# A change to a kernel

A Trainium2 kernel in Tile. Each change is traced through the code before it is run; then its result is given, and at the end why.

## The inputs

From the reference program:

~~~python
kernel_name = 'mk_conv_seq_d2_conv_nchw128_22acc5'
~~~

The reference program's inputs, by name, type and shape:

~~~text
x: float32 [4, 128, 128, 128]
L0_conv_mlp_w1: float32 [256, 128]
L0_conv_mlp_b1: float32 [256]
L0_conv_mlp_w2: float32 [128, 256]
L0_conv_mlp_b2: float32 [128]
L0_conv_in_proj_w: float32 [512, 128]
L0_conv_conv_w: float32 [256, 1, 4]
L0_conv_conv_b: float32 [256]
L0_conv_x_proj_w: float32 [40, 256]
L0_conv_dt_proj_w: float32 [256, 8]
L0_conv_dt_proj_b: float32 [256]
L0_conv_A_log: float32 [256, 16]
L0_conv_D: float32 [256]
L0_conv_out_proj_w: float32 [128, 256]
L0_conv_gn_w: float32 [128]
L0_conv_gn_b: float32 [128]
L1_conv_gn_gamma: float32 [256]
L1_conv_gn_beta: float32 [256]
L1_conv_agg_w: float32 [128, 256]
L1_conv_agg_b: float32 [128]
L1_conv_wg_w: float32 [4, 128]
L1_conv_wg_b: float32 [4]
L1_conv_filt_w: float32 [4, 128, 128, 65, 2]
L1_conv_residual_weight: float32 []
~~~

## The kernel

This version passes the check below.

~~~python
from collections import defaultdict
from contextlib import ExitStack
from functools import partial
from types import SimpleNamespace
import concourse.bass as bass
import concourse.tile as tile
from concourse import mybir
from concourse._compat import with_exitstack
F32 = mybir.dt.float32
AF = mybir.ActivationFunctionType
ALU = mybir.AluOpType
AX = mybir.AxisListType
PSUM = bass.MemoryType.PSUM
DRAM = bass.MemoryType.DRAM
P = 128
T = 512
DG = 32
SQ = 4
NP = 16
CC = 8
EPS = 1e-5
@with_exitstack
def kernel_body(ctx: ExitStack, tc: tile.TileContext, a: dict, out: bass.AP):
    nc = tc.nc
    x = a["x"]
    B, C, H, W = x.shape
    L = H * W
    NCH = L // T
    DI = a["mlp_w1T"].shape[1]
    NH = DI // P
    NS = (a["x_wT"].shape[1] - a["dt_wT"].shape[0]) // 2
    NG = NS // SQ
    ND = P // DG
    R = a["dt_wT"].shape[0]
    NX = R + 2 * NS
    KC = a["conv_wT"].shape[0]
    HALO = KC - 1
    WF = W // 2 + 1
    NF = a["wg_wT"].shape[1]
    cpool = ctx.enter_context(tc.tile_pool(name="const", bufs=1))
    dpool = ctx.enter_context(tc.tile_pool(name="dram", bufs=1, space=DRAM))
    loads = [0]
    def const(name, shape, src):
        t = cpool.tile(shape, F32, tag=name, name=name)
        eng = (nc.sync, nc.scalar)[loads[0] % 2]
        loads[0] += 1
        eng.dma_start(out=t, in_=src)
        return t
    def col(name):
        n = a[name].shape[0] // P
        return const(name, [P, n], a[name].rearrange("(j p) -> p j", p=P))
    w1 = const("w1", [P, DI], a["mlp_w1T"])
    b1 = col("mlp_b1")
    w2 = const("w2", [P, NH, C], a["mlp_w2T"].rearrange("(j p) c -> p j c", p=P))
    b2 = col("mlp_b2")
    win = const("win", [P, 2 * DI], a["in_wT"])
    cb = col("conv_b")
    wx = const("wx", [P, NH, NX], a["x_wT"].rearrange("(j p) r -> p j r", p=P))
    wdt = const("wdt", [R, DI], a["dt_wT"])
    bdt = col("dt_b")
    alog = const("alog", [P, NH * NG * ND], a["alog_q"])
    sel = const("sel", [P, DG], a["c_sel"])
    dvec = col("D")
    wo = const("wo", [P, NH, C], a["out_wT"].rearrange("(j p) c -> p j c", p=P))
    gnw = col("gn_w")
    gnb = col("gn_b")
    ident = const("ident", [P, P], a["c_ident"])
    g0 = const("g0", [P, P], a["c_g0"])
    g1 = const("g1", [P, P], a["c_g1"])
    gam = col("gn_gamma")
    bet = col("gn_beta")
    wagg = const("wagg", [P, 2, C], a["agg_wT"].rearrange("(j p) o -> p j o", p=P))
    bagg = col("agg_b")
    wwg = const("wwg", [P, NF], a["wg_wT"])
    bwg = const("bwg", [P, NF], a["wg_b"].partition_broadcast(P))
    resw = const("resw", [P, 1], a["residual_weight"].partition_broadcast(P))
    eps = cpool.tile([P, 1], F32, tag="eps", name="eps")
    nc.vector.memset(eps, EPS)
    ones = cpool.tile([P, P], F32, tag="ones", name="ones")
    nc.vector.memset(ones, 1.0)
    amat = cpool.tile([P, NH * NG * ND], F32, tag="amat", name="amat")
    nc.scalar.activation(amat, alog, AF.Exp)
    nc.vector.tensor_scalar_mul(amat, amat, -1.0)
    diag = cpool.tile([P, NH, P], F32, tag="diag", name="diag")
    for j in range(NH):
        nc.vector.tensor_scalar_mul(diag[:, j, :], ident, dvec[:, j : j + 1])
    wck = cpool.tile([P, KC, DI], F32, tag="wck", name="wck")
    with tc.tile_pool(name="taps", bufs=1) as taps:
        cwb = taps.tile([P, KC, DI], F32, tag="cwb", name="cwb")
        nc.sync.dma_start(out=cwb, in_=a["conv_wT"].partition_broadcast(P))
        for t in range(KC):
            nc.vector.tensor_mul(wck[:, t, :], win[:, 0:DI], cwb[:, t, :])
    weff0 = cpool.tile([P, C], F32, tag="weff0", name="weff0")
    nc.vector.tensor_scalar_mul(weff0, wagg[:, 0, :], gam[:, 0:1])
    nc.vector.scalar_tensor_tensor(weff0, wagg[:, 1, :], gam[:, 1:2], weff0, ALU.mult, ALU.add)
    bias0 = cpool.tile([P, 1], F32, tag="bias0", name="bias0")
    wts = [cpool.tile([P, NF], F32, tag=f"wts{b}", name=f"wts{b}") for b in range(B)]
    x1 = [dpool.tile([C, H, W], F32, tag=f"x1_{b}", name=f"x1_{b}") for b in range(B)]
    x1flat = [t.rearrange("c h w -> c (h w)") for t in x1]
    xflat = x.rearrange("b c h w -> b c (h w)")
    shared = SimpleNamespace(**{k: v for k, v in locals().items() if k not in ("ctx", "tc")})
    block0(tc, shared)
    block1(tc, shared)
def block0(tc, s):
    nc, B, NCH, NH, NS, NG, ND, R, NX, KC, HALO, C, L, NF, DI = (
        s.nc, s.B, s.NCH, s.NH, s.NS, s.NG, s.ND, s.R, s.NX, s.KC, s.HALO, s.C, s.L, s.NF, s.DI,
    )
    NT = T // P
    with ExitStack() as ctx:
        def pool(name, bufs, **kw):
            return ctx.enter_context(tc.tile_pool(name=name, bufs=bufs, **kw))
        p1 = pool("p1", 1)
        p2 = pool("p2", 2)
        hpool = pool("hb", 4)
        tiny = pool("tiny", 2)
        dbc = pool("dbc", 2, space=DRAM)
        dob = pool("dob", 2, space=DRAM)
        psp = pool("psp", 2, space=PSUM)
        psy = pool("psy", 1, space=PSUM)
        pst = pool("pst", 1, space=PSUM)
        psd = pool("psd", 2, space=PSUM)
        def psum(n):
            return psp.tile([P, T], F32, tag="pp", name=f"pp_{n}")
        pb0 = psum("bias0")
        for j in range(2):
            nc.tensor.matmul(pb0[:, 0:1], s.wagg[:, j, :], s.bet[:, j : j + 1], start=j == 0, stop=j == 1)
        nc.vector.tensor_add(s.bias0, pb0[:, 0:1], s.bagg)
        st = {}
        stats = {}
        outs = {}
        def replicated(ap):
            return ap.rearrange("d (o t) -> o d t", o=1).to_broadcast([SQ, DG, T])
        def pre(k):
            b, i = divmod(k, NCH)
            d = st[k] = {}
            ps = {}
            def load():
                xt = d["xt"] = p1.tile([P, T], F32, tag="xt", name=f"xt_{k}")
                nc.sync.dma_start(out=xt, in_=s.xflat[b, :, i * T : (i + 1) * T])
            def h1_mm():
                for j in range(NH):
                    ps["h", j] = psum(f"h1_{k}_{j}")
                    nc.tensor.matmul(ps["h", j], s.w1[:, j * P : (j + 1) * P], d["xt"], start=True, stop=True)
            def h1_act():
                d["h1"] = p1.tile([P, NH, T], F32, tag="h1", name=f"h1_{k}")
                for j in range(NH):
                    nc.scalar.activation(d["h1"][:, j, :], ps["h", j], AF.Relu, bias=s.b1[:, j : j + 1])
            def xm_mm():
                ps["xm"] = psum(f"xm_{k}")
                for j in range(NH):
                    nc.tensor.matmul(ps["xm"], s.w2[:, j, :], d["h1"][:, j, :], start=j == 0, stop=j == NH - 1)
            def xm_act():
                xm = d["xm"] = p2.tile([P, HALO + T], F32, tag="xm", name=f"xm_{k}")
                if i == 0:
                    nc.vector.memset(xm[:, 0:HALO], 0.0)
                else:
                    nc.scalar.copy(xm[:, 0:HALO], st[k - 1]["xm"][:, T : T + HALO])
                nc.scalar.activation(xm[:, HALO:], ps["xm"], AF.Identity, bias=s.b2)
            def z_mm():
                for j in range(NH):
                    ps["z", j] = psum(f"z_{k}_{j}")
                    w = s.win[:, DI + j * P : DI + (j + 1) * P]
                    nc.tensor.matmul(ps["z", j], w, d["xm"][:, HALO:], start=True, stop=True)
            def z_act():
                d["zs"] = p2.tile([P, NH, T], F32, tag="zs", name=f"zs_{k}", bufs=3)
                for j in range(NH):
                    nc.scalar.copy(d["zs"][:, j, :], ps["z", j])
            def cv_mm(j):
                ps["cv", j] = psum(f"cv_{k}_{j}")
                for t in range(KC):
                    w = s.wck[:, t, j * P : (j + 1) * P]
                    nc.tensor.matmul(ps["cv", j], w, d["xm"][:, t : t + T], start=t == 0, stop=t == KC - 1)
            def silu_act():
                u = d["u"] = p2.tile([P, NH, T], F32, tag="u", name=f"u_{k}")
                for j in range(NH):
                    nc.scalar.activation(u[:, j, :], ps["cv", j], AF.Silu, bias=s.cb[:, j : j + 1])
                nc.scalar.activation(d["zs"], d["zs"], AF.Silu)
            def xd_mm():
                ps["xd"] = psum(f"xd_{k}")
                for j in range(NH):
                    nc.tensor.matmul(
                        ps["xd"][0:NX, :], s.wx[:, j, :], d["u"][:, j, :], start=j == 0, stop=j == NH - 1
                    )
            def xd_act():
                xd = d["xd"] = p2.tile([NX, T], F32, tag="xd", name=f"xd_{k}")
                nc.scalar.copy(xd, ps["xd"][0:NX, :])
                bc = d["bc"] = dbc.tile([2, NS, T], F32, tag="bc", name=f"bc_{k}")
                nc.sync.dma_start(out=bc.rearrange("q s t -> (q s) t"), in_=xd[R:NX, :])
            def bc_load():
                for q, tag in enumerate("BC"):
                    t = d[tag] = p2.tile([P, NG - 1 + q, T], F32, tag=f"r{tag}", name=f"r{tag}_{k}")
                    for g in range(1 - q, NG):
                        rows = d["bc"][q, g * SQ : (g + 1) * SQ, :].rearrange("s (o t) -> s o t", o=1)
                        nc.sync.dma_start(out=t[:, g - 1 + q, :], in_=rows.to_broadcast([SQ, DG, T]))
            def dt_mm():
                for j in range(NH):
                    ps["dt", j] = psum(f"dt_{k}_{j}")
                    nc.tensor.matmul(
                        ps["dt", j], s.wdt[:, j * P : (j + 1) * P], d["xd"][0:R, :], start=True, stop=True
                    )
            def dt_act():
                delta = d["dn"] = p1.tile([P, NH, T], F32, tag="delta", name=f"delta_{k}")
                d["dd"] = dbc.tile([2, DI, T], F32, tag="dd", name=f"dd_{k}")
                for j in range(NH):
                    nc.scalar.activation(delta[:, j, :], ps["dt", j], AF.Softplus, bias=s.bdt[:, j : j + 1])
                for j in range(NH):
                    nc.sync.dma_start(out=d["dd"][0, j * P : (j + 1) * P, :], in_=delta[:, j, :])
            def xd_turn():
                ps["xt"] = turned(f"xdt_{k}")
                for t in range(NT):
                    nc.tensor.transpose(ps["xt"][:, t, 0:NX], d["xd"][:, t * P : (t + 1) * P], s.ident[0:NX, 0:NX])
            def xd_turn_act():
                d["xdt"] = p1.tile([P, NT, NX], F32, tag="xdt", name=f"xdt_{k}")
                nc.scalar.copy(d["xdt"], ps["xt"][:, :, 0:NX])
            def du_turn(h):
                ps["dut"] = turned(f"dut_{k}_{h}")
                for t in range(2):
                    for j in range(NH):
                        at = (2 * h + t) * P
                        nc.tensor.transpose(
                            ps["dut"][:, 2 * t + j, :], d["dn"][:, j, at : at + P], s.ident
                        )
            def bt_act(h, n0, n1):
                if h == n0 == 0:
                    d["bt"] = p2.tile([P, NT, NH * ND, SQ, DG], F32, tag="bt", name=f"bt_{k}")
                for n in range(n0, n1):
                    t, q = divmod(n, SQ)
                    src = ps["dut"][:, 2 * t : 2 * t + 2, :].rearrange("p j (g d) -> p (j g) d", d=DG)
                    nc.scalar.activation(
                        d["bt"][:, 2 * h + t, :, q, :], src, AF.Copy, scale=d["xdt"][:, 2 * h + t, R + q : R + q + 1]
                    )
            def du_pool(j):
                du = d["dn"][:, j, :]
                nc.gpsimd.tensor_tensor(du, du, d["u"][:, j, :], ALU.mult)
                nc.sync.dma_start(out=d["dd"][1, j * P : (j + 1) * P, :], in_=du)
            def rep_load(j):
                for q, tag in enumerate(("delta", "du")):
                    t = d[tag, j] = p2.tile([P, ND, T], F32, tag=f"r{tag}", name=f"r{tag}_{k}_{j}")
                    for g in range(ND):
                        r = j * P + g * DG
                        nc.sync.dma_start(out=t[:, g, :], in_=replicated(d["dd"][q, r : r + DG, :]))
            return [
                (-9, "pe", load), (-7, "pe", h1_mm), (-6, "act", h1_act), (-5, "pe", xm_mm), (-4, "act", xm_act),
                (-3, "pe", z_mm), (-2, "act", z_act), (-1, "pe", partial(cv_mm, 0)), (0, "pe", partial(cv_mm, 1)),
                (2, "act", silu_act), (3, "pe", xd_mm), (4, "act", xd_act), (5, "pe", dt_mm), (5, "act", bc_load),
                (6, "act", dt_act), (7, "pool", partial(du_pool, 0)), (8, "pool", partial(du_pool, 1)),
                (9, "act", partial(rep_load, 0)), (16, "pe", partial(rep_load, 1)),
                (5, "pe", xd_turn), (5, "act", xd_turn_act), (9, "pe", partial(du_turn, 0)),
                (9, "act", partial(bt_act, 0, 0, 2)), (10, "act", partial(bt_act, 0, 2, 4)),
                (11, "act", partial(bt_act, 0, 4, 8)), (12, "pe", partial(du_turn, 1)),
                (12, "act", partial(bt_act, 1, 0, 2)), (13, "act", partial(bt_act, 1, 2, 6)),
                (14, "act", partial(bt_act, 1, 6, 8)),
            ]
        def turned(n):
            return pst.tile([P, NT, P], F32, tag="pt", name=f"pt_{n}")
        def place(r, p):
            return (p - r) % ND
        def dbu(u):
            k, r = divmod(u, NH * NG)
            j, r = divmod(r, NG)
            d = st[k]
            hb = d["hb", j, r] = hpool.tile([P, ND, T], F32, tag="hb", name=f"hb_{k}_{j}_{r}")
            p = 1
            while p < NG:
                m = place(r, p)
                n = min(NG - p, ND - m)
                nc.gpsimd.tensor_tensor(
                    hb[:, p : p + n, :], d["du", j][:, m : m + n, :], d["B"][:, p - 1 : p - 1 + n, :], ALU.mult
                )
                p += n
        def pair(n):
            k, r = divmod(n, NP)
            u, p = divmod(r, ND // 2)
            j, r = divmod(u, NG)
            return k, j, r, 2 * p
        def dbu_turn(n):
            k, j, r, p = pair(n)
            d = st[k]
            ps = d["ps", j, r, p] = psd.tile([P, 2, T], F32, tag="da", name=f"ps_{k}_{j}_{r}_{p}")
            if p == 0:
                for t in range(NT):
                    src = d["bt"][:, t, j * ND + place(r, 0), :, :].rearrange("p s d -> p (s d)")
                    nc.tensor.transpose(ps[:, 0, t * P : (t + 1) * P], src, s.ident)
        def exps(n):
            k, j, r, p = pair(n)
            d = st[k]
            for q in range(2):
                m = place(r, p + q)
                if p + q:
                    da = d["ps", j, r, p][:, q, :]
                else:
                    da = d["da0"] = p2.tile([P, T], F32, tag="da", name=f"da_{k}_{j}_{r}")
                c = (j * NG + p + q) * ND + m
                nc.scalar.activation(da, d["delta", j][:, m, :], AF.Exp, scale=s.amat[:, c : c + 1])
        def scans(n):
            k, j, r, p = pair(n)
            d = st[k]
            hb = d["hb", j, r][:, p : p + 2, :]
            ps = d.pop(("ps", j, r, p))
            dve = p > 0 and not (k % 2 and j == 1 and r == 2)
            last = d["last", j, r, p] = tiny.tile([P, 2], F32, tag=f"st{j}_{r}_{p}", name=f"st_{k}_{j}_{r}_{p}")
            h = ps if dve else p2.tile([P, 2, T], F32, tag="h", name=f"h_{k}_{j}_{r}_{p}")
            for q in range(2):
                da, b = (ps, hb[:, q, :]) if p + q else (d.pop("da0"), ps[:, q, :])
                da = da[:, q, :] if p + q else da
                init = 0.0 if k % NCH == 0 else st[k - 1]["last", j, r, p][:, q : q + 1]
                nc.vector.tensor_tensor_scan(h[:, q, :], da, b, init, ALU.mult, ALU.add)
            eng = nc.vector if dve else nc.gpsimd
            eng.tensor_tensor(hb, h, d["C"][:, p : p + 2, :], ALU.mult)
            nc.scalar.copy(last, h[:, :, T - 1])
        def sums(u):
            k, r = divmod(u, NH * NG)
            j, r = divmod(r, NG)
            d = st[k]
            if r == 0:
                y = d["y", j] = psy.tile([P, T], F32, tag="y", name=f"y_{k}_{j}")
                nc.tensor.matmul(y, s.diag[:, j, :], d["u"][:, j, :], start=True, stop=False)
            y = d["y", j]
            for p in range(ND):
                m = place(r, p)
                nc.tensor.matmul(
                    y[m * DG : (m + 1) * DG, :], s.sel, d["hb", j, r][:, p, :], start=False, stop=r == NG - 1
                )
        def post(k):
            b, i = divmod(k, NCH)
            d = st[k]
            def gate(j):
                nc.vector.tensor_mul(d["zs"][:, j, :], d["zs"][:, j, :], d["y", j])
            def o_mm():
                d["po"] = psum(f"o_{k}")
                for j in range(NH):
                    nc.tensor.matmul(d["po"], s.wo[:, j, :], d["zs"][:, j, :], start=j == 0, stop=j == NH - 1)
            def o_act():
                if i == 0:
                    stats[b] = tiny.tile([P, NCH, 6], F32, tag="stats", name=f"stats_{b}")
                    outs[b] = dob.tile([C, L], F32, tag="ob", name=f"ob_{b}")
                d["o"] = p2.tile([P, T], F32, tag="o", name=f"o_{k}", bufs=3)
                nc.scalar.copy(d["o"], d["po"])
                nc.sync.dma_start(out=outs[b][:, i * T : (i + 1) * T], in_=d["o"])
            def o_stats():
                nc.vector.bn_stats(stats[b][:, i, :], d["o"])
                st.pop(k - 1, None)
            return [
                (26, "gate", partial(gate, 0)), (34, "gate", partial(gate, 1)), (35, "pe", o_mm), (36, "act", o_act),
                (50, "dve", o_stats),
            ]
        def group_norm(b, mat, which, stat, at, then):
            g = {}
            def small(n, m=1):
                g[n] = tiny.tile([P, m], F32, tag=n, name=f"{n}_{which}_{b}")
                return g[n]
            def aggregate():
                nc.vector.bn_aggr(small("mv", 2), stat().rearrange("p n q -> p (n q)"))
            def mean_mm():
                ps = g["ps"] = psum(f"gm_{which}_{b}")
                nc.tensor.matmul(ps[:, 0:1], mat, g["mv"][:, 0:1], start=True, stop=True)
            def spread_act():
                mv = g["mv"]
                nc.scalar.copy(small("mean"), g["ps"][:, 0:1])
                q = small("q")
                nc.scalar.activation(q, mv[:, 0:1], AF.Square, scale=-1.0, bias=g["mean"])
                nc.scalar.activation(q, q, AF.Identity, bias=mv[:, 1:2])
            def var_mm():
                ps = g["ps"] = psum(f"gv_{which}_{b}")
                nc.tensor.matmul(ps[:, 0:1], mat, g["q"], start=True, stop=True)
            def root_act():
                nc.scalar.activation(small("rstd"), g["ps"][:, 0:1], AF.Sqrt, bias=s.eps)
            def invert():
                nc.vector.reciprocal(g["rstd"], g["rstd"])
                then(g["mean"], g["rstd"])
            return [
                (at, "dve", aggregate), (at, "end", mean_mm), (at + 1, "act", spread_act), (at + 3, "pe", var_mm),
                (at + 3, "act", root_act), (at + 3, "dve", invert),
            ]
        def finish(b):
            g = {}
            def start(mean, rstd):
                for n in ("scale", "bias"):
                    g[n] = tiny.tile([P, 1], F32, tag=n, name=f"{n}_{b}")
                nc.scalar.activation(g["scale"], s.gnw, AF.Identity, scale=rstd)
                nc.scalar.activation(g["bias"], mean, AF.Identity, scale=g["scale"])
                nc.scalar.activation(g["bias"], g["bias"], AF.Identity, scale=-1.0, bias=s.gnb)
                g["stat"] = tiny.tile([P, NCH, 6], F32, tag="stats1", name=f"stats1_{b}")
            def norm_load(i):
                xr = g["x", i] = p2.tile([P, T], F32, tag="xr", name=f"xr_{b}_{i}")
                o = g["o", i] = p2.tile([P, T], F32, tag="o", name=f"of_{b}_{i}", bufs=3)
                nc.sync.dma_start(out=xr, in_=s.xflat[b, :, i * T : (i + 1) * T])
                nc.sync.dma_start(out=o, in_=outs[b][:, i * T : (i + 1) * T])
            def norm_act(i):
                nc.scalar.activation(g["o", i], g["o", i], AF.Silu, bias=g["bias"], scale=g["scale"])
            def norm_mm(i):
                g["px", i] = psum(f"xr_{b}_{i}")
                nc.tensor.matmul(g["px", i], s.ident, g.pop(("x", i)), start=True, stop=True)
            def norm_dve(i):
                o = g.pop(("o", i))
                nc.vector.tensor_add(o, o, g.pop(("px", i)))
                nc.vector.bn_stats(g["stat"][:, i, :], o)
                nc.sync.dma_start(out=s.x1flat[b][:, i * T : (i + 1) * T], in_=o)
            def middle(mean, rstd):
                g["mean"] = mean
                g["weff"] = tiny.tile([P, C], F32, tag="weff", name=f"weff_{b}")
                nc.scalar.activation(g["weff"], s.weff0, AF.Identity, scale=rstd)
                g["acc"] = tiny.tile([P, NCH], F32, tag="acc", name=f"acc_{b}")
            def bias_mm():
                g["ps"] = psum(f"bv_{b}")
                nc.tensor.matmul(g["ps"][:, 0:1], g["weff"], g["mean"], start=True, stop=True)
            def bias_act():
                g["bv"] = tiny.tile([P, 1], F32, tag="bv", name=f"bv_{b}")
                nc.scalar.activation(g["bv"], g["ps"][:, 0:1], AF.Identity, scale=-1.0, bias=s.bias0)
            def agg_load(i):
                x1 = g["x1", i] = p2.tile([P, T], F32, tag="xr", name=f"x1_{b}_{i}")
                nc.sync.dma_start(out=x1, in_=s.x1flat[b][:, i * T : (i + 1) * T])
            def agg_mm(i):
                ps = g["pa", i] = psum(f"agg_{b}_{i}")
                nc.tensor.matmul(ps, g["weff"], g.pop(("x1", i)), start=True, stop=True)
            def agg_act(i):
                ps = g.pop(("pa", i))
                nc.scalar.activation(ps, ps, AF.Relu, bias=g["bv"], accum_out=g["acc"][:, i : i + 1])
            def pool_dve():
                g["pooled"] = tiny.tile([P, 1], F32, tag="pooled", name=f"pooled_{b}")
                nc.vector.reduce_sum(g["pooled"], g["acc"], axis=AX.X)
            def pool_act():
                g["pbc"] = tiny.tile([P, P], F32, tag="pbc", name=f"pbc_{b}")
                nc.scalar.activation(g["pbc"], s.ones, AF.Identity, scale=g["pooled"])
            def logits_mm():
                g["ps"] = psum(f"lg_{b}")
                nc.tensor.matmul(g["ps"][:, 0:NF], g["pbc"], s.wwg, start=True, stop=True)
            def logits_dve():
                lg = g["lg"] = tiny.tile([P, NF], F32, tag="lg", name=f"lg_{b}")
                mx = g["mx"] = tiny.tile([P, 1], F32, tag="mx", name=f"mx_{b}")
                nc.vector.scalar_tensor_tensor(lg, g["ps"][:, 0:NF], 1.0 / L, s.bwg, ALU.mult, ALU.add)
                nc.vector.reduce_max(mx, lg, axis=AX.X)
            def softmax_act():
                mx, lg = g["mx"], g["lg"]
                nc.scalar.mul(mx, mx, -1.0)
                total = g["total"] = tiny.tile([P, 1], F32, tag="total", name=f"total_{b}")
                nc.scalar.activation(lg, lg, AF.Exp, bias=mx, accum_out=total)
            def softmax_dve():
                nc.vector.reciprocal(g["total"], g["total"])
            def weights_act():
                nc.scalar.activation(s.wts[b], g["lg"], AF.Identity, scale=g["total"])
            todo = group_norm(b, s.g0, 0, lambda: stats[b], NP + 7, start)
            for i in range(NCH):
                c = (2 + i // 2) * NP
                r = i % 2
                todo += [
                    (c - 3 + r, "pe", partial(norm_load, i)), (c + 2, "act", partial(norm_act, i)),
                    (c + 7, "pe", partial(norm_mm, i)), (c + 8, "gate", partial(norm_dve, i)),
                ]
            c += NP
            todo += group_norm(b, s.g1, 1, lambda: g["stat"], c - 8, middle)
            todo += [(c - 4, "pe", bias_mm), (c - 4, "act", bias_act)]
            for i in range(NCH):
                todo += [
                    (c + 4, "dve", partial(agg_load, i)), (c + 7, "pe", partial(agg_mm, i)),
                    (c + 8, "act", partial(agg_act, i)),
                ]
                c += NP * (i % 2)
            return todo + [
                (c, "dve", pool_dve), (c + 1, "act", pool_act), (c + 4, "pe", logits_mm), (c + 4, "dve", logits_dve),
                (c + 5, "act", softmax_act), (c + 6, "dve", softmax_dve), (c + 7, "act", weights_act),
            ]
        n_chunks = B * NCH
        todo = defaultdict(list)
        for k in range(n_chunks):
            for at, phase, f in pre(k) + post(k):
                todo[at + (k - 1) * NP, phase].append(f)
        for b in range(B):
            for at, phase, f in finish(b):
                todo[at + (b + 1) * NCH * NP, phase].append(f)
        for n in range(n_chunks * NP):
            todo[n - 1, "exps"].append(partial(exps, n))
            todo[n - 1, "turn"].append(partial(dbu_turn, n))
            todo[n, "scans"].append(partial(scans, n))
            if n % 2 == 0:
                todo[n - 2, "dbu"].append(partial(dbu, n // 2))
            else:
                todo[n + 2, "sums"].append(partial(sums, n // 2))
        slots = [n for n, _ in todo]
        with tc.manual_schedule():
            for n in range(min(slots), max(slots) + 1):
                for phase in ("sums", "turn", "pe", "exps", "act", "pool", "dbu", "gate", "scans", "dve", "end"):
                    for f in todo[n, phase]:
                        f()
def block1(tc, s):
    nc, B, C, H, W, WF, NF = s.nc, s.B, s.C, s.H, s.W, s.WF, s.NF
    filt = s.a["filt_w"].rearrange("f c h w q -> h f c (w q)")
    with ExitStack() as ctx:
        def pool(name, bufs, **kw):
            return ctx.enter_context(tc.tile_pool(name=name, bufs=bufs, **kw))
        p1 = pool("fc", 1)
        p2 = pool("f2", 2)
        p3 = pool("f3", 3)
        psa = pool("psa", 2, space=PSUM)
        psx = pool("psx", 2, space=PSUM)
        psz = pool("psz", 2, space=PSUM)
        pso = pool("pso", 2, space=PSUM)
        def const(name, shape):
            t = p1.tile(shape, F32, tag=name, name=name)
            nc.sync.dma_start(out=t, in_=s.a[name])
            return t
        fh = const("c_fh", [H, 2 * H])
        fwr = const("c_fwr", [W, 2 * WF])
        fwi = const("c_fwi", [W, 2 * WF])
        ihc = const("c_ihc", [H, H])
        ihs = const("c_ihs", [H, H])
        iw = const("c_iw", [W, W])
        def load(c0):
            ft = p2.tile([H, NF, CC, 2 * WF], F32, tag="ft", name=f"ft_{c0}")
            for f in range(NF):
                nc.sync.dma_start(out=ft[:, f], in_=filt[:, f, c0 : c0 + CC, :])
            return ft
        def load_x(c0, b):
            xt = p3.tile([H, CC, W], F32, tag="xt1", name=f"xt1_{c0}_{b}", bufs=4)
            nc.sync.dma_start(out=xt, in_=s.x1[b][c0 : c0 + CC].rearrange("c h w -> h c w"))
            return xt
        def forward(c0, b, ft, xt):
            n = f"{c0}_{b}"
            wb = p2.tile([H, CC, 2 * WF], F32, tag="wb", name=f"wb_{n}")
            nc.vector.tensor_scalar_mul(wb, ft[:, 0], s.wts[b][0:H, 0:1])
            for f in range(1, NF):
                nc.vector.scalar_tensor_tensor(wb, ft[:, f], s.wts[b][0:H, f : f + 1], wb, ALU.mult, ALU.add)
            xs = p2.tile([H, CC, 2, WF], F32, tag="xs", name=f"xs_{n}")
            for m in range(0, CC, 2):
                pa = psa.tile([W, 2, 2 * H], F32, tag="pa", name=f"pa_{n}_{m}")
                for q in range(2):
                    nc.tensor.matmul(pa[:, q, :], xt[:, m + q, :], fh, start=True, stop=True)
                sa = p3.tile([W, 2, 2 * H], F32, tag="sa", name=f"sa_{n}_{m}")
                nc.scalar.copy(sa, pa)
                px = psx.tile([H, 2, 2 * WF], F32, tag="px", name=f"px_{n}_{m}")
                for q in range(2):
                    nc.tensor.matmul(px[:, q, :], sa[:, q, 0:H], fwr, start=True, stop=False)
                    nc.tensor.matmul(px[:, q, :], sa[:, q, H:], fwi, start=False, stop=True)
                nc.scalar.copy(xs[:, m : m + 2].rearrange("h c q k -> h c (q k)"), px)
            return wb, xs
        def multiply(c0, b, wb, xs):
            n = f"{c0}_{b}"
            def t(tag, k=WF):
                return p2.tile([H, CC, k], F32, tag=tag, name=f"{tag}_{n}")
            wv = wb.rearrange("h c (k q) -> h c k q", q=2)
            wre, wim = wv[:, :, :, 0], wv[:, :, :, 1]
            sq = p2.tile([H, CC, 2, WF], F32, tag="sq", name=f"sq_{n}")
            nc.scalar.activation(sq, xs, AF.Square)
            re, im = t("re"), t("im")
            nc.gpsimd.tensor_tensor(re, sq[:, :, 0, :], sq[:, :, 1, :], ALU.subtract)
            nc.vector.scalar_tensor_tensor(im, xs[:, :, 0, :], 2.0, xs[:, :, 1, :], ALU.mult, ALU.mult)
            rr, ii, ri, ir = t("rr"), t("ii"), t("ri"), t("ir")
            nc.gpsimd.tensor_tensor(rr, re, wre, ALU.mult)
            nc.vector.tensor_tensor(ii, im, wim, ALU.mult)
            nc.gpsimd.tensor_tensor(ri, re, wim, ALU.mult)
            nc.vector.tensor_tensor(ir, im, wre, ALU.mult)
            y1, y2 = t("y1", W), t("y2", W)
            nc.vector.tensor_tensor(y1[:, :, 0:WF], rr, ii, ALU.subtract)
            nc.gpsimd.tensor_tensor(y1[:, :, WF:], ri[:, :, 1 : WF - 1], ir[:, :, 1 : WF - 1], ALU.add)
            nc.vector.tensor_tensor(y2[:, :, 0:WF], ri, ir, ALU.add)
            nc.gpsimd.tensor_tensor(y2[:, :, WF:], ii[:, :, 1 : WF - 1], rr[:, :, 1 : WF - 1], ALU.subtract)
            return y1, y2
        def inverse(c0, b, xt, y1, y2):
            n = f"{c0}_{b}"
            ot = p2.tile([H, CC, W], F32, tag="ot", name=f"ot_{n}")
            for m in range(0, CC, 4):
                pz = psz.tile([W, 4, H], F32, tag="pz", name=f"pz_{n}_{m}")
                for q in range(4):
                    nc.tensor.matmul(pz[:, q, :], y1[:, m + q, :], ihc, start=True, stop=False)
                    nc.tensor.matmul(pz[:, q, :], y2[:, m + q, :], ihs, start=False, stop=True)
                sz = p3.tile([W, 4, H], F32, tag="sz", name=f"sz_{n}_{m}")
                nc.scalar.copy(sz, pz)
                po = pso.tile([H, 4, W], F32, tag="po", name=f"po_{n}_{m}")
                for q in range(4):
                    nc.tensor.matmul(po[:, q, :], sz[:, q, :], iw, start=True, stop=True)
                nc.vector.scalar_tensor_tensor(
                    ot[:, m : m + 4], xt[:, m : m + 4], s.resw[0:H], po, ALU.mult, ALU.add
                )
            nc.sync.dma_start(out=s.out[b, c0 : c0 + CC].rearrange("c h w -> h c w"), in_=ot)
        units = [(c0, b) for c0 in range(0, C, CC) for b in range(B)]
        fts = {0: load(0)}
        xts = {units[0]: load_x(*units[0])}
        spectra = {}
        for n in range(len(units) + 1):
            if n + 1 < len(units):
                c0, b = units[n + 1]
                if c0 not in fts:
                    fts[c0] = load(c0)
                xts[c0, b] = load_x(c0, b)
            if n < len(units):
                c0, b = units[n]
                spectra[c0, b] = forward(c0, b, fts[c0], xts[c0, b])
            if n:
                u = units[n - 1]
                y1, y2 = multiply(*u, *spectra.pop(u))
                inverse(*u, xts.pop(u), y1, y2)
def _layout(inputs):
    import numpy as np
    v = {k: np.asarray(x) for k, x in inputs.items()}
    p0 = {k[len("L0_conv_"):]: x for k, x in v.items() if k.startswith("L0_conv_")}
    p1 = {k[len("L1_conv_"):]: x for k, x in v.items() if k.startswith("L1_conv_")}
    _, C, H, W = v["x"].shape
    out = {
        "x": v["x"],
        "mlp_w1T": p0["mlp_w1"].T,
        "mlp_w2T": p0["mlp_w2"].T,
        "in_wT": p0["in_proj_w"].T,
        "conv_wT": p0["conv_w"][:, 0, :].T,
        "alog_q": p0["A_log"].reshape(2, 4, 32, 4, 4).transpose(4, 2, 0, 3, 1).reshape(128, 32),
        "x_wT": p0["x_proj_w"].T,
        "dt_wT": p0["dt_proj_w"].T,
        "dt_b": p0["dt_proj_b"],
        "out_wT": p0["out_proj_w"].T,
        "agg_wT": p1["agg_w"].T,
        "wg_wT": p1["wg_w"].T,
        "residual_weight": p1["residual_weight"].reshape(1),
    }
    for k in ("mlp_b1", "mlp_b2", "conv_b", "D", "gn_w", "gn_b"):
        out[k] = p0[k]
    for k in ("gn_gamma", "gn_beta", "agg_b", "wg_b", "filt_w"):
        out[k] = p1[k]
    def groups(n):
        g = np.arange(C) // (C // n)
        return (g[:, None] == g[None, :]) * (n / C)
    def angle(n, rows, cols):
        return 2 * np.pi * ((np.asarray(rows)[:, None] * np.asarray(cols)[None, :]) % n) / n
    h, w, k = np.arange(H), np.arange(W), np.arange(W // 2 + 1)
    ah, aw, ai = angle(H, h, h), angle(W, w, k), angle(W, k, w)
    twice = np.where((k == 0) | (k == W // 2), 1.0, 2.0)[:, None]
    consts = {
        "c_ident": np.eye(C),
        "c_sel": np.tile(np.eye(32), (4, 1)),
        "c_g0": groups(4),
        "c_g1": groups(16),
        "c_fh": np.concatenate([np.cos(ah), -np.sin(ah)], 1) / np.sqrt(H),
        "c_fwr": np.concatenate([np.cos(aw), -np.sin(aw)], 1) / np.sqrt(W),
        "c_fwi": np.concatenate([np.sin(aw), np.cos(aw)], 1) / np.sqrt(W),
        "c_ihc": np.cos(ah) / np.sqrt(H),
        "c_ihs": -np.sin(ah) / np.sqrt(H),
        "c_iw": np.concatenate([twice * np.cos(ai), -2.0 * np.sin(ai[1:-1])], 0) / np.sqrt(W),
    }
    out |= {k: np.asarray(x, np.float32) for k, x in consts.items()}
    return {k: np.ascontiguousarray(x) for k, x in out.items()}
def kernel(**inputs):
    import numpy as _np
    import concourse.bacc as _bacc
    from concourse.bass_utils import run_bass_kernel_spmd as _run
    nc = _bacc.Bacc("TRN2", target_bir_lowering=False, num_devices=1)
    arrays, args = {}, {}
    for name, v in _layout(inputs).items():
        arrays[f"in_{name}"] = v
        args[name] = nc.dram_tensor(f"in_{name}", v.shape, mybir.dt.from_np(v.dtype), kind="ExternalInput").ap()
    shape = arrays["in_x"].shape
    out = nc.dram_tensor("out_0", shape, F32, kind="ExternalOutput").ap()
    with tile.TileContext(nc) as tc:
        kernel_body(tc, args, out)
    r = _run(nc, [arrays], core_ids=[0])
    return _np.asarray(r.results[0]["out_0"])
~~~

## The check

Each version is built for the chip and then run in the instruction-level simulator with its race detector on. The run must end, and the outputs must be finite and agree with the reference within bounds. A version can fail by a data race, a semaphore race, a deadlock, NaN or inf, wrong values, a read of memory that it has not written, or a refusal by the build. The simulator fills memory that was never written with NaN and refuses most reads of bytes that still belong to an earlier tile. Tile gives a tile its slot at its first write; tiles of one tag take their slots in the order in which the code first writes them, while other ready work may be reordered; a deadlock over slots is found when the kernel is built.

## Change 1, to the kernel above

~~~diff
--- before.py
+++ after.py
@@ -242,14 +242,14 @@
             return [
                 (-9, "pe", load), (-7, "pe", h1_mm), (-6, "act", h1_act), (-5, "pe", xm_mm), (-4, "act", xm_act),
                 (-3, "pe", z_mm), (-2, "act", z_act), (-1, "pe", partial(cv_mm, 0)), (0, "pe", partial(cv_mm, 1)),
-                (2, "act", silu_act), (3, "pe", xd_mm), (4, "act", xd_act), (5, "pe", dt_mm), (5, "act", bc_load),
-                (6, "act", dt_act), (7, "pool", partial(du_pool, 0)), (8, "pool", partial(du_pool, 1)),
-                (9, "act", partial(rep_load, 0)), (16, "pe", partial(rep_load, 1)),
-                (5, "pe", xd_turn), (5, "act", xd_turn_act), (9, "pe", partial(du_turn, 0)),
-                (9, "act", partial(bt_act, 0, 0, 2)), (10, "act", partial(bt_act, 0, 2, 4)),
-                (11, "act", partial(bt_act, 0, 4, 8)), (12, "pe", partial(du_turn, 1)),
-                (12, "act", partial(bt_act, 1, 0, 2)), (13, "act", partial(bt_act, 1, 2, 6)),
-                (14, "act", partial(bt_act, 1, 6, 8)),
+                (2, "act", silu_act), (3, "pe", xd_mm), (4, "act", xd_act), (5, "pe", dt_mm), (5, "pe", xd_turn),
+                (5, "act", bc_load), (6, "act", dt_act), (7, "act", xd_turn_act), (7, "pool", partial(du_pool, 0)),
+                (7, "pool", partial(du_pool, 1)), (8, "pe", partial(du_turn, 0)), (9, "act", partial(rep_load, 0)),
+                (8, "act", partial(bt_act, 0, 0, 3)), (9, "act", partial(bt_act, 0, 3, 4)),
+                (10, "act", partial(bt_act, 0, 4, 7)), (11, "act", partial(bt_act, 0, 7, 8)),
+                (12, "pe", partial(du_turn, 1)), (12, "act", partial(bt_act, 1, 0, 3)),
+                (13, "act", partial(bt_act, 1, 3, 4)), (14, "act", partial(bt_act, 1, 4, 8)),
+                (16, "pe", partial(rep_load, 1)),
             ]
         def turned(n):
             return pst.tile([P, NT, P], F32, tag="pt", name=f"pt_{n}")
@@ -341,7 +341,7 @@
                 nc.vector.bn_stats(stats[b][:, i, :], d["o"])
                 st.pop(k - 1, None)
             return [
-                (26, "gate", partial(gate, 0)), (34, "gate", partial(gate, 1)), (35, "pe", o_mm), (36, "act", o_act),
+                (26, "gate", partial(gate, 0)), (34, "gate", partial(gate, 1)), (36, "pe", o_mm), (36, "act", o_act),
                 (50, "dve", o_stats),
             ]
         def group_norm(b, mat, which, stat, at, then):
@@ -479,7 +479,7 @@
         slots = [n for n, _ in todo]
         with tc.manual_schedule():
             for n in range(min(slots), max(slots) + 1):
-                for phase in ("sums", "turn", "pe", "exps", "act", "pool", "dbu", "gate", "scans", "dve", "end"):
+                for phase in ("turn", "sums", "pe", "exps", "act", "pool", "dbu", "gate", "scans", "dve", "end"):
                     for f in todo[n, phase]:
                         f()
 def block1(tc, s):
~~~

### Trace

1. Hunks in order.
- Hunk 1, the `pre(k)` list: `xd_turn_act` goes from slot 5 to 7, `du_pool(1)` from 8 to 7, `du_turn(0)` from 9 to 8. The `bt_act` ranges are recut and start at slot 8. `dt_mm`, `xd_turn`, `bc_load`, `dt_act`, `rep_load` and `du_turn(1)` keep their slots. Tags touched: `pt` (PSUM, 1 buffer), `xdt`, `delta` (1 each), `bt` (2), `dd`.
- Hunk 2: `o_mm` goes from 35 to 36 "pe". Tag `pp` (2 banks), reads of `zs`.
- Hunk 3: phase "turn" goes ahead of "sums". Tags `da` in `psd`, `y`, `hb`.

2. Coverage of `bt`. Half 0 runs n = 0-2, 3, 4-6, 7; half 1 runs 0-2, 3, 4-7. With `t, q = divmod(n, SQ)` each (t, q) of both halves is written exactly once. The tile is created under `if h == n0 == 0`, met only by `bt_act(0, 0, 3)` at slot 8, the first of the calls. A call such as (0, 3, 4) has n0 = 3 and does not create it again; (1, 0, 3) has h = 1, and `h == n0 == 0` is false. All 16 writes exist.

3. When `bt` is read. With base (k-1)*16, pair n = 16k sits at relative slot 16 and `dbu_turn` runs one slot earlier, 15. The last `bt_act` is at 14 "act". For k = 0 these are absolute slots -2 and -1. The swap of "turn" and "sums" stays inside one slot, so it cannot move the read before 14. With two `bt` buffers, `bt_k` takes over from `bt_{k-2}`, whose last transpose (unit 7, relative 29) is at -3 on k's clock; the new first write is at 8. Closed.

4. The single `pt` bank. Sequence per chunk: `xd_turn` at 5 pe writes it, `xd_turn_act` at 7 act reads it, `du_turn(0)` at 8 pe writes a new tile, `bt_act(0, ...)` reads it at 8 through 11, `du_turn(1)` at 12 pe writes the third, `bt_act(1, ...)` ends at 14. Next chunk's `xd_turn` is at 21. Does any writer come before its predecessor's last reader? 7 < 8, 11 < 12, 14 < 21: no. The rebinding of `ps["dut"]` at 12 also follows the last half-0 reader at 11.

5. `xdt` is written at 7 and first used as a scale at 8; the previous chunk's last use is at 14 - 16 = -2. Its one buffer suffices. `R + q` for q in 0..3 stays within columns copied by `ps["xt"][:, :, 0:NX]`.

6. `delta`. `dt_act` at 6 writes it and issues the DMA to `dd[0]`; both `du_pool` at 7 then overwrite it in place with delta*u. Could the store be overtaken? It is emitted before the overwrite, and Tile tracks that write-after-read. `du_turn(0)` at 8 reads `d["dn"]` after both `du_pool` calls (j = 0 and 1, 7 "pool"), so it transposes the product in both halves, as before. Moving `du_turn(0)` without `du_pool(1)` would have read plain delta for j = 1; the diff moves both. `rep_load(0)` at 9 reads `dd[0]` and `dd[1]`, stored at 6 and 7; `rep_load(1)` at 16 likewise.

7. Engine waits of the earlier `du_turn(0)`. TensorE at slot 8 waits on GpSimd's `du_pool(1)` at slot 7. GpSimd ahead of it holds `scans` products of slots up to 6 and `dbu` up to slot 6. `dbu(u)` at 2u-2 needs the `hb` of u-4 released by `sums(u-4)` at 2u-5, earlier on TensorE. No instruction there needs a TensorE instruction after slot 8. No cycle.

8. `o_mm` at 36. Its operands: gate(1) at 34 wrote `zs[:, 1]`, gate(0) at 26. `o_act` is at 36 "act", after "pe" of that slot, so `d["po"]` exists. `zs` has 3 buffers: `z_act(k+3)` writes at -2, and `o_mm(k)` is at 36 - 48 = -12 on that clock. Safe.

9. `pp` order. Slot 36 of k is slot 4 of k+2. There `cv` tiles are read by `silu_act` at 2, `xd_mm` takes one bank at 3, `o_mm` the other at 4, `o_act(k)` and `xd_act(k+2)` read both in 4 "act", and `dt_mm` takes two at 5. All fit.
The tight case is `logits_mm`, also at slot 4 "pe" (c is a multiple of 16) when one image's finish overlaps the next image's chunks. It is appended after `o_mm`, so the order is xd, o, lg, with lg waiting for `o_act`. Is there a ring? ScalarE in slot 4 runs exps, `o_act`, `xd_act`; `o_act` needs `o_mm`, which is ahead of lg on TensorE; `xd_act` needs `xd_mm` at 3. Neither needs lg. Then dt1 waits for `logits_dve` at 4 "dve", which needs only lg. No ring. Formerly lg waited for `o_act` in that same slot, so the shape of the wait is alike.

10. Other `pp` users against the new ScalarE order. In the second group norm, `mean_mm` at 8 "end" holds a bank and next chunk's second `h1_mm` at 9 pe waits for `spread_act` at 9 act. Ahead of that on ScalarE is `bt_act(0, 3, 4)`, which needs `du_turn(0)`, now at 8 pe, before `h1_mm`. In the first group norm, `spread_act` at 8 follows `bt_act(0, 0, 3)`, whose `du_turn(0)` is already issued. Closed.

11. The phase swap. At odd slot m, `dbu_turn(m+1)` takes the `da` buffer of pair m-1, last read by `scans(m-1)` in slot m-1 (its two scans). Those rely on sums up to slot m-1 only, not on the sums of slot m, now behind the transposes. `sums` then reads `hb` of pairs m-3 and m-2, and a fresh `y` waits for gates: y(k,1) starts at 27 after gate(0) at 26, y(k+1,0) at 35 after gate(1) at 34. Nothing that `dbu_turn` waits on lies behind it.

12. Accumulation flags. The transposes now fall before a `sums` group rather than after it. They go to `psd` banks while `y` has its own; the Trainium skill on PSUM states that a `first_mm` write clears bits only in the bank of its output. The open `y` group is untouched.

13. No tile grows and no pool changes, so space and bank totals (2 + 1 + 1 + 4 = 8 in `block0`) stay. The riskiest new access is `du_turn(0)` at slot 8, closed by `(7, "pool", partial(du_pool, 1))` for its data and `(7, "act", xd_turn_act)` for its bank. No fault found; the forecast is that the version builds and matches the reference.

Verdict before the run: it passes the check (chance of passing: 92 in 100).

### Result

The version deadlocked.

~~~text
DeadlockException: Deadlock detected!
Tile pp_gm_0_1_24517 (needed by I-24518, InstMatmult from kernel.py::356) is waiting for a slot of tag 'pp' of pool 'psp' (bufs=2); all of that tag's slots are held by pp_agg_0_30_24497, pp_agg_0_31_24499.
Tile rdelta_66_1_24726 (needed by I-24727, InstDMACopy from kernel.py::241) is waiting for a slot of tag 'rdelta' of pool 'p2' (bufs=2); all of that tag's slots are held by rdelta_65_1_24324, rdelta_66_0_24562.
If the tiles on a line above must be live at the same time, raise bufs= for their tag or give some of them another tag.
  line 650, in kernel: with tile.TileContext(nc) as tc:
~~~

## Trying a fix

The message names `pp_gm_0_1`: image 1's first `mean_mm` finds both `pp` banks held by `agg_0_30` and `agg_0_31`. With `NCH` 32, both `agg_mm` run at 512 + 528 + 7 = 1047 "pe", `mean_mm` at 1024 + 23 = 1047 "end", and both `agg_act` at 1048 "act". Chunk 66 has base 1040, so the change's `(8, "act", partial(bt_act, 0, 0, 3))` is queued on ScalarE ahead of `agg_act`. It needs `du_turn(0)` of 1048 "pe", behind `mean_mm` on TensorE: a ring. The `rdelta` line likely follows from stopped ScalarE. Step 10 missed the aggregation banks. A repair must free a bank before `bt_act`; running `agg_act` at `c + 7` does so and keeps every changed line. Moving `mean_mm` later would strand the second group norm behind `h1_mm`.

~~~diff
--- before.py
+++ after.py
@@ -454,5 +454,5 @@
                 todo += [
                     (c + 4, "dve", partial(agg_load, i)), (c + 7, "pe", partial(agg_mm, i)),
-                    (c + 8, "act", partial(agg_act, i)),
+                    (c + 7, "act", partial(agg_act, i)),
                 ]
                 c += NP * (i % 2)
~~~

Both `agg_act` calls now precede `mean_mm` and the slot-8 `bt_act` in program order, and need only `agg_mm` of the same slot's "pe", whose banks `dt_act` freed at slot 6. `bv` is ready since `c - 4`. `spread_act` after `bt_act` remains closed because `du_turn(0)` needs no `pp` bank. No tile or buffer count changes. The remaining risk is another crossing at `logits_mm` or in the swapped phases; the recounted orders show none. Chance of passing: 91 in 100.

The patched version passed the check.

The run confirms that with `agg_act` at `c + 7` the whole order can be built and the values agree; the patched version was not run on a chip. It cures the ring, keeps all of the change, and gives up the slot between `agg_mm` and `agg_act` on ScalarE. "A repair must free a bank before `bt_act`" is too strong: starting the first group norm at `NP + 8` would put `mean_mm` behind both `agg_act` in program order and part this ring too; not run.

## Why change 1 failed

The rule that decides: under `tc.manual_schedule()` each engine keeps the emission order of the `todo` loops, and within one slot and phase chunk work, appended first, precedes `finish` work. With two banks in `psp`, a wait for a bank is safe only if neither the releasing instruction nor anything ahead of it needs work queued behind the waiter. Before the change, `du_turn(0)` and its first `bt_act` stood at slot 9, after both `agg_act`.

On a chip. The build stops while the instructions are being ordered, so no program exists and nothing reaches a chip.

The trace in hindsight. Step 10 went wrong: "In the first group norm, `spread_act` at 8 follows `bt_act(0, 0, 3)`, whose `du_turn(0)` is already issued." It assumed that `mean_mm` had already obtained a bank, and it took being issued for being able to run. It never laid the previous image's aggregation over this image's group norm.

Step 7's "No cycle" followed GpSimd and omitted `mean_mm`, the TensorE instruction of the previous slot's "end" that stands ahead of `du_turn(0)`. Step 13's two quoted entries settle the data and the `pt` bank only. Step 9 did consider one image's finish over the next image's chunks, but for `logits_mm`, not for `agg_mm` against the group norm. The patched version leaves both moved entries where the change put them, so the moves themselves were sound once the banks were released a slot earlier.

To carry over. When a producer and its reader on another engine move to an earlier slot in a hand-ordered schedule, list every holder and waiter of each shared tag around that slot, including overlapping work of the previous image. Then check on each in-order engine whether the moved reader now precedes the instruction that frees a buffer while its producer stands behind the instruction that waits for that buffer.
